# A change to a kernel

A Trainium2 kernel in Tile for eight cores. Each change is traced through the code before it is run; then its result is given, and at the end why.

## The inputs

From the reference program:

~~~python
kernel_name = 'mk_flamingo_gated_d1_seqx_r8_a6b4cd'
~~~

The reference program's inputs, by name, type and shape, before any split over the cores:

~~~text
x: bfloat16 [2, 512, 128]
ctx_1024: bfloat16 [2, 77, 128]
g_xattn: bfloat16 [1]
g_ffn: bfloat16 [1]
L0_xattn_ln_g: bfloat16 [128]
L0_xattn_ln_b: bfloat16 [128]
L0_xattn_cln_g: bfloat16 [128]
L0_xattn_cln_b: bfloat16 [128]
L0_xattn_Wq: bfloat16 [128, 1024]
L0_xattn_Wkv: bfloat16 [128, 128]
L0_xattn_Wo: bfloat16 [1024, 128]
L0_xattn_Wff1: bfloat16 [128, 1024]
L0_xattn_Wff2: bfloat16 [512, 128]
L0_ffn_gate_w: bfloat16 [128, 8]
L0_ffn_gate_b: bfloat16 [8]
L0_ffn_w1: bfloat16 [8, 128, 512]
L0_ffn_w3: bfloat16 [8, 128, 512]
L0_ffn_w2: bfloat16 [8, 512, 128]
~~~

## The kernel

This version passes the check below.

~~~python
from concourse import mybir
import concourse.bass as bass
from concourse.masks import make_identity
ALU = mybir.AluOpType
ACT = mybir.ActivationFunctionType
AX = mybir.AxisListType
BF = mybir.dt.bfloat16
F32 = mybir.dt.float32
ET = mybir.EngineType
NCORES = 8
D = 128
T = 128
J = 77
H = 16
NP = 8
DH = 64
E = 8
FF = 512
EPS = 1e-5
def input_shard_spec():
    return {
        "x": ("core_a", ("core_b", "hbm"), None),
        "ctx_1024": ("core_a", None, None),
    }
def kernel(tc, ins, outs):
    nc = tc.nc
    out = outs[0]
    col = lambda name: ins[name][:].rearrange("(p o) -> p o", o=1)
    V, S, G, P = nc.vector, nc.scalar, nc.gpsimd, nc.tensor
    with (
        tc.tile_pool(name="const", bufs=1) as cp,
        tc.tile_pool(name="work", bufs=1) as wp,
        tc.tile_pool(name="rot", bufs=3) as rp,
        tc.tile_pool(name="ps", bufs=3, space=bass.MemoryType.PSUM) as pp,
        tc.manual_schedule(engines={ET.PE, ET.Activation, ET.DVE, ET.Pool, ET.SP}),
    ):
        def bank(kind, shape, dt=F32):
            return pp.tile(shape, dt, tag=kind, name="ps_" + kind, bufs=2 if kind == "o" else 3)
        def dummy(n, w=512, kind="a"):
            ps = bank(kind, [128, 512])
            for _ in range(n):
                P.matmul(ps[:, 0:w], lhsT=zeros[:, 0:128], rhs=zeros[:, 0:w], start=True, stop=True)
        x = cp.tile([T, D], BF, name="x")
        nc.sync.dma_start(out=x[:], in_=ins["x"][0, :, :])
        ctx = cp.tile([J, D], BF, name="ctx")
        S.dma_start(out=ctx[:], in_=ins["ctx_1024"][0, :, :])
        xv = cp.tile([D, 2], F32, name="xv")
        cvb = cp.tile([D, 2], BF, name="cvb")
        nc.sync.dma_start(out=cvb[:, 0:1], in_=col("L0_xattn_cln_g"))
        nc.sync.dma_start(out=cvb[:, 1:2], in_=col("L0_xattn_cln_b"))
        G.dma_start(out=xv[:, 0:1], in_=col("L0_xattn_ln_g"))
        G.dma_start(out=xv[:, 1:2], in_=col("L0_xattn_ln_b"))
        wq = cp.tile([D, NP, 128], BF, name="wq")
        nc.sync.dma_start(out=wq[:], in_=ins["L0_xattn_Wq"][:, :].rearrange("d (p k) -> d p k", p=NP))
        wkv = cp.tile([D, 4, DH], BF, name="wkv")
        nc.sync.dma_start(out=wkv[:, 1::2, :], in_=ins["L0_xattn_Wkv"][:, :].rearrange("d (t k) -> d t k", t=2))
        wffg = cp.tile([D, FF], BF, name="wffg")
        nc.sync.dma_start(out=wffg[:], in_=ins["L0_xattn_Wff1"][:, FF:2 * FF])
        wffh = cp.tile([D, FF], BF, name="wffh")
        nc.sync.dma_start(out=wffh[:], in_=ins["L0_xattn_Wff1"][:, 0:FF])
        wo = cp.tile([128, 4, 2, D], BF, name="wo")
        nc.sync.dma_start(out=wo[:], in_=ins["L0_xattn_Wo"][:, :].rearrange("(g k c) d -> k g c d", k=128, c=2))
        wff2 = cp.tile([128, 4, D], BF, name="wff2")
        nc.sync.dma_start(out=wff2[:], in_=ins["L0_xattn_Wff2"][:, :].rearrange("(p c) d -> p c d", c=4))
        gate_w = cp.tile([D, E], BF, name="gate_w")
        nc.sync.dma_start(out=gate_w[:], in_=ins["L0_ffn_gate_w"][:, :])
        w1 = [cp.tile([D, 2, FF], BF, name=f"w1_{i}") for i in range(4)]
        w3 = [cp.tile([D, 2, FF], BF, name=f"w3_{i}") for i in range(4)]
        w2 = [cp.tile([128, 2, 4, D], BF, name=f"w2_{i}") for i in range(4)]
        for i in range(4):
            s = slice(2 * i, 2 * i + 2)
            nc.sync.dma_start(out=w1[i][:], in_=ins["L0_ffn_w1"][s, :, :].rearrange("e d f -> d e f"))
            nc.sync.dma_start(out=w3[i][:], in_=ins["L0_ffn_w3"][s, :, :].rearrange("e d f -> d e f"))
            nc.sync.dma_start(out=w2[i][:], in_=ins["L0_ffn_w2"][s, :, :].rearrange("e (p c) d -> p e c d", c=4))
        epsc = cp.tile([128, 2], F32, name="epsc")
        V.memset(epsc[:, 0:1], EPS)
        V.memset(epsc[:, 1:2], EPS * EPS)
        zeros = cp.tile([128, 512], BF, name="zeros")
        V.memset(zeros[:], 0.0)
        dum = cp.tile([128, 4], F32, name="dum")
        S.activation(dum[:, 0:1], epsc[:, 0:1], ACT.Sqrt)
        ident = cp.tile([128, 128], BF, name="ident")
        V.memset(ident[:], 0.0)
        make_identity(nc, ident[:], nomemset=True)
        gts = cp.tile([128, 2], BF, name="gts")
        G.dma_start(out=gts[:, 0:1], in_=ins["g_xattn"][:].rearrange("(o e) -> o e", o=1).broadcast_to([128, 1]))
        G.dma_start(out=gts[:, 1:2], in_=ins["g_ffn"][:].rearrange("(o e) -> o e", o=1).broadcast_to([128, 1]))
        gate_b = cp.tile([128, E], BF, name="gate_b")
        G.dma_start(out=gate_b[:], in_=ins["L0_ffn_gate_b"][:].rearrange("(o e) -> o e", o=1).broadcast_to([128, E]))
        kb = cp.tile([128, 2 * J], BF, name="kb")
        V.memset(wkv[:, 0::2, :], 0.0)
        v1 = wp.tile([J, DH + 1], BF, name="v1")
        V.memset(v1[:, DH:DH + 1], 1.0)
        dummy(7)
        def stats(src, n, name):
            st = rp.tile([n, 6], F32, name=name + "_st", tag=name + "_st")
            V.bn_stats(out=st[:], in_=src)
            mv = rp.tile([n, 2], F32, name=name + "_mv", tag=name + "_mv")
            V.bn_aggr(out=mv[:], in_=st[:])
            sd = rp.tile([n, 1], F32, name=name + "_sd", tag=name + "_sd")
            return mv, sd
        mvx, sdx = stats(x[:], T, "x")
        S.activation(sdx[:], mvx[:, 1:2], ACT.Sqrt, scale=1.0 + EPS, bias=epsc[:, 1:2])
        mvc, sdc = stats(ctx[:], J, "c")
        S.activation(sdc[:], mvc[:, 1:2], ACT.Sqrt, bias=epsc[:J, 0:1])
        S.activation(dum[:, 1:2], epsc[:, 0:1], ACT.Exp)
        rsx = wp.tile([T, 1], F32, name="rsx")
        V.reciprocal(rsx[:], sdx[:])
        z = wp.tile([T, D], BF, name="z")
        V.tensor_scalar(z[:], x[:], mvx[:, 0:1], rsx[:], op0=ALU.subtract, op1=ALU.mult)
        zps = bank("o", [128, T], BF)
        P.transpose(zps[:], z[:], ident[:])
        rsc = wp.tile([J, 1], F32, name="rsc")
        V.reciprocal(rsc[:], sdc[:])
        cn = wp.tile([J, D], BF, name="cn")
        V.tensor_scalar(cn[:], ctx[:], mvc[:, 0:1], rsc[:], op0=ALU.subtract, op1=ALU.mult)
        cps = bank("o", [128, J], BF)
        P.transpose(cps[:], cn[:], ident[:J, :J])
        cv = cp.tile([D, 2], F32, name="cv")
        V.tensor_copy(cv[:], cvb[:])
        xnT = wp.tile([128, T], BF, name="xnT")
        V.tensor_scalar(xnT[:], zps[:], xv[:, 0:1], xv[:, 1:2], op0=ALU.mult, op1=ALU.add)
        cnT = wp.tile([128, J], BF, name="cnT")
        V.tensor_scalar(cnT[:], cps[:], cv[:, 0:1], cv[:, 1:2], op0=ALU.mult, op1=ALU.add)
        qT = [wp.tile([128, 2, T], BF, name=f"qT{g}") for g in range(4)]
        def q_mm(g):
            ps = bank("b" if g == 3 else "a", [128, 2, T])
            for i in range(2):
                P.matmul(ps[:, i, :], lhsT=wq[:, 2 * g + i, :], rhs=xnT[:], start=True, stop=True)
            return ps
        def ff_mm(w):
            ps = bank("o", [128, 4, T])
            for c in range(4):
                P.matmul(ps[:, c, :], lhsT=w[:, c::4], rhs=xnT[:], start=True, stop=True)
            return ps
        nm = [wp.tile([T, 4], BF, name=f"nm{g}") for g in range(4)]
        def sim(g):
            sp = bank("a", [T, 4, J])
            for i in range(2):
                P.matmul(sp[:, 2 * i:2 * i + 2, :].rearrange("t h j -> t (h j)"), lhsT=qT[g][:, i, :], rhs=kb[:], start=True, stop=True)
            return sp
        def simT(g):
            tp = bank("b", [J, 2, 2, T])
            for par in range(2):
                P.matmul(tp[:, par].rearrange("j i t -> j (i t)"), lhsT=kb[:, par * J:(par + 1) * J], rhs=qT[g][:].rearrange("k i t -> k (i t)"), start=(par == 0), stop=False)
            return tp
        def submax(g, tp):
            for par in range(2):
                for i in range(2):
                    h = 2 * i + par
                    P.matmul(tp[:, par, i, :], lhsT=nm[g][:, h:h + 1].broadcast_to([T, J]), rhs=ident[:], start=False, stop=(par == 1 and i == 1))
        def expo(g, tp):
            ex = wp.tile([J, 2, 2, T], BF, name=f"ex{g}")
            S.activation(ex[:].rearrange("j a i t -> j (a i t)"), tp[:].rearrange("j a i t -> j (a i t)"), ACT.Exp)
            return ex
        tg = cp.tile([128, 3], F32, name="tg")
        def av_mm(g, ex):
            ap_ = bank("a", [T, 4, DH + 1])
            for par in range(2):
                for i in range(2):
                    P.matmul(ap_[:, 2 * i + par, :], lhsT=ex[:, par, i, :], rhs=v1[:], start=True, stop=True)
            return ap_
        def recip(ap_):
            rc = rp.tile([T, 4], F32, name="rc", tag="rc")
            V.reciprocal(rc[:], ap_[:, :, DH])
            return rc
        def norm(g, ap_, rc):
            an = wp.tile([T, 4 * DH], BF, name=f"an{g}")
            V.tensor_tensor(an[:].rearrange("t (h k) -> t h k", h=4), ap_[:, :, 0:DH], rc[:].unsqueeze(2).broadcast_to([T, 4, DH]), op=ALU.mult)
            return an
        avT = [wp.tile([128, 2, T], BF, name=f"avT{g}") for g in range(4)]
        def av_tr(g, an):
            ps = bank("o", [128, 2, T], BF)
            for c in range(2):
                P.transpose(ps[:, c, :], an[:, c::2], ident[:])
            return ps
        q_act = (False, True, False, True)
        t_act = (True, True, False, False)
        tile_of = {}
        wkv_f = wkv[:].rearrange("d t k -> d (t k)")
        th, u, hh, s = (wp.tile([128, 4, T], BF, name=n) for n in ("th", "u", "hh", "s"))
        ops_ = None
        def kv(op):
            if op == "k":
                kps = tile_of["k"] = bank("b", [128, 2 * J])
                P.matmul(kps[:, 0:J], lhsT=wkv_f[:, 64:192], rhs=cnT[:], start=True, stop=True)
                P.matmul(kps[:, J:2 * J], lhsT=wkv_f[:, 0:128], rhs=cnT[:], start=True, stop=True)
            elif op == "kb":
                S.activation(kb[:], tile_of["k"][:], ACT.Copy, scale=DH ** -0.5)
            elif op == "v":
                tile_of["v"] = bank("b", [J, DH])
                P.matmul(tile_of["v"][:], lhsT=cnT[:], rhs=wkv[:, 3, :], start=True, stop=True)
            else:
                S.activation(v1[:, 0:DH], tile_of["v"][:], ACT.Identity, scale=tg[:J, 0:1])
        def gates(op):
            if op == "tg":
                S.activation(tg[:, 0:1], gts[:, 0:1], ACT.Tanh)
            elif op == "tg1":
                S.activation(tg[:, 1:2], gts[:, 1:2], ACT.Tanh)
            elif op == "tg2":
                G.tensor_scalar(tg[:, 2:3], tg[:, 0:1], 0.5, None, op0=ALU.mult)
            else:
                S.activation(dum[:, 2:3], epsc[:, 0:1], ACT.Sqrt)
        def glu(op):
            if op == "fg":
                tile_of["fg"] = ff_mm(wffg)
            elif op == "fh":
                tile_of["fh"] = ff_mm(wffh)
            elif op == "th":
                S.activation(th[:], tile_of["fg"][:], ACT.Tanh, scale=0.5)
            elif op == "u":
                V.scalar_tensor_tensor(u[:], th[:], 1.0, tile_of["fg"][:], op0=ALU.add, op1=ALU.mult)
            elif op == "hh":
                S.activation(hh[:], tile_of["fh"][:], ACT.Identity, scale=tg[:, 2:3])
            elif op == "sp":
                G.tensor_tensor(s[:, 0:2, :], u[:, 0:2, :], hh[:, 0:2, :], op=ALU.mult)
            else:
                V.tensor_tensor(s[:, 2:4, :], u[:, 2:4, :], hh[:, 2:4, :], op=ALU.mult)
        def into_x1(op, stop):
            if op == "xa":
                P.matmul(ops_[:, 0:D], lhsT=ident[:], rhs=x[:], start=True, stop=False)
                return
            n = int(op[1])
            for i in range(2):
                if op[0] == "w":
                    lhsT, rhs = avT[n][:, i, :], wo[:, n, i, :]
                else:
                    lhsT, rhs = s[:, 2 * n + i, :], wff2[:, 2 * n + i, :]
                P.matmul(ops_[:, 0:D], lhsT=lhsT, rhs=rhs, start=False, stop=stop and i == 1)
        def attend(kind, g):
            t = tile_of
            if kind == "q":
                t["q", g] = q_mm(g)
            elif kind == "Q":
                if q_act[g]:
                    S.copy(qT[g][:], t["q", g][:])
                else:
                    V.tensor_copy(qT[g][:], t["q", g][:])
            elif kind == "s":
                t["s", g] = sim(g)
            elif kind == "r":
                V.tensor_reduce(out=nm[g][:], in_=t["s", g][:], axis=AX.X, op=ALU.max, negate=True)
            elif kind == "t":
                t["t", g] = simT(g)
            elif kind == "x":
                submax(g, t["t", g])
            elif kind == "e":
                t["e", g] = expo(g, t["t", g])
            elif kind == "a":
                t["a", g] = av_mm(g, t["e", g])
            elif kind == "c":
                t["c", g] = recip(t["a", g])
            elif kind == "n":
                t["n", g] = norm(g, t["a", g], t["c", g])
            elif kind == "p":
                t["p", g] = av_tr(g, t["n", g])
            elif t_act[g]:
                S.copy(avT[g][:], t["p", g][:])
            else:
                V.tensor_copy(avT[g][:], t["p", g][:])
        order = (
            "q1 q2 k Q1 q3 Q2 q0 kb fg Q3 Q0 s1 v t1 th r1 s3 s0 t3 tg r3 x1 v1 tg2 r0 s2 x3 e1 r2 t0 x0 e3 u a1 "
            "t2 e0 x2 c1 a3 fh n1 e2 a0 c3 xa p1 hh c0 a2 n0 c2 T1 n3 p0 sp tg1 n2 w1 T0 p3 sd ld p2 T3 f0 w0 T2 "
            "f1 w3 w2 "
        ).split()
        final = [op for op in order if op[0] in "wf" and op not in ("fg", "fh")][-1]
        for op in order:
            if op in ("k", "kb", "v", "v1"):
                kv(op)
            elif op in ("tg", "tg1", "tg2", "ld"):
                gates(op)
            elif op in ("fg", "fh", "th", "u", "hh", "sp", "sd"):
                glu(op)
            elif op == "xa" or op[0] in "wf":
                if op == "xa":
                    ops_ = bank("b", [T, 512])
                into_x1(op, op == final)
            else:
                attend(op[0], int(op[1]))
        dummy(5)
        mvm, sdm = stats(ops_[:, 0:D], T, "m")
        S.activation(sdm[:], mvm[:, 1:2], ACT.Sqrt, bias=epsc[:, 0:1])
        S.activation(dum[:, 3:4], epsc[:, 0:1], ACT.Silu)
        rsm = wp.tile([T, 1], F32, name="rsm")
        V.reciprocal(rsm[:], sdm[:])
        y = wp.tile([T, D], BF, name="y")
        V.tensor_scalar(y[:], ops_[:, 0:D], mvm[:, 0:1], rsm[:], op0=ALU.subtract, op1=ALU.mult)
        yps = bank("a", [128, T], BF)
        P.transpose(yps[:], y[:], ident[:])
        yT = wp.tile([128, T], BF, name="yT")
        V.tensor_copy(yT[:], yps[:])
        x1 = wp.tile([T, D], F32, name="x1")
        S.copy(x1[:], ops_[:, 0:D])
        lg = wp.tile([T, E], F32, name="lg")
        m8 = wp.tile([T, 8], F32, name="m8")
        hs = wp.tile([T, 1], F32, name="hs")
        tl = wp.tile([T, E], F32, name="tl")
        mk = wp.tile([T, E], F32, name="mk")
        cw = wp.tile([T, E], F32, name="cw")
        aps, bps, sas, hes, outs_e, tmps = {}, {}, {}, {}, {}, {}
        on_pool = (2, 4)
        last = 7
        acc = [x1]
        def up(e, w, store, kind):
            i, r = divmod(e, 2)
            store[e] = bank(kind, [128, 4, T])
            for c in range(4):
                P.matmul(store[e][:, c, :], lhsT=w[i][:, r, c::4], rhs=yT[:], start=True, stop=True)
        def silu(e):
            sas[e] = wp.tile([128, 4, T], BF, name=f"sa{e}")
            S.activation(sas[e][:], aps[e][:], ACT.Silu)
        def copy_b(e):
            bb = wp.tile([128, 4, T], BF, name=f"bb{e}")
            S.copy(bb[:], bps[e][:])
            bps[e] = bb
        def mul(e):
            hes[e] = wp.tile([128, 4, T], BF, name=f"he{e}")
            (G if e in on_pool else V).tensor_tensor(hes[e][:], sas[e][:], bps[e][:], op=ALU.mult)
        def down(e):
            i, r = divmod(e, 2)
            outs_e[e] = bank("a", [T, D])
            for c in range(4):
                P.matmul(outs_e[e][:], lhsT=hes[e][:, c, :], rhs=w2[i][:, r, c, :], start=(c == 0), stop=(c == 3))
        def accum(e):
            nacc = wp.tile([T, D], BF if e == last else F32, name=f"acc{e}")
            V.scalar_tensor_tensor(nacc[:], outs_e[e][:], cw[:, e:e + 1], acc[0][:], op0=ALU.mult, op1=ALU.add)
            acc[0] = nacc
        def scale_out(e):
            tmps[e] = wp.tile([T, D], F32, name=f"tmp{e}")
            S.activation(tmps[e][:], outs_e[e][:], ACT.Identity, scale=cw[:, e:e + 1])
        def accum_pool(e):
            nacc = wp.tile([T, D], F32, name=f"acc{e}")
            G.tensor_tensor(nacc[:], tmps[e][:], acc[0][:], op=ALU.add)
            acc[0] = nacc
        def router(step):
            nonlocal lps
            if step == "lps":
                lps = bank("a", [T, E])
                P.matmul(lps[:], lhsT=yT[:], rhs=gate_w[:], start=True, stop=True)
            elif step == "lg":
                V.tensor_tensor(lg[:], lps[:], gate_b[:], op=ALU.add)
            elif step == "max":
                V.max(out=m8[:], in_=lg[:])
            elif step == "hs":
                G.tensor_scalar(hs[:], m8[:, 0:1], m8[:, 1:2], -0.5, op0=ALU.add, op1=ALU.mult)
            elif step == "mk":
                G.tensor_scalar(mk[:], lg[:], m8[:, 1:2], 0.5, op0=ALU.is_ge, op1=ALU.mult)
            elif step == "mk2":
                G.tensor_scalar(mk[:], mk[:], tg[:, 1:2], None, op0=ALU.mult)
            elif step == "tl":
                S.activation(tl[:], lg[:], ACT.Tanh, bias=hs[:])
            elif step == "cw":
                V.scalar_tensor_tensor(cw[:], tl[:], 1.0, mk[:], op0=ALU.add, op1=ALU.mult)
        lps = None
        plan = (
            "a0 lps a5 s0.0 lg b0 max b5 hs s5.0 m0.0 a4 mk b4 tl mk2 s4.0 a6 m5.0 o0 s6.0 b6 cw a3 "
            "acc0 c4 o5 m6.0 a1 s3.0 b3 m4.0 acc5 b2 s1.0 m3.0 b1 c2 a2 o6 m1.0 s2.0 a7 o4 acc6 s7.0 o3 "
            "m2.0 o1 acc4 t3 b7 acc1 m7.0 p3 o2 o7 acc2 acc7 "
        )
        for op in plan.split():
            if op in ("lps", "lg", "max", "hs", "mk", "mk2", "tl", "cw"):
                router(op)
                continue
            if op.startswith("acc"):
                accum(int(op[3:]))
                continue
            kind, e = op[0], int(op[1])
            if kind == "a":
                up(e, w1, aps, "o")
            elif kind == "b":
                up(e, w3, bps, "b")
            else:
                {"s": silu, "c": copy_b, "m": mul, "o": down, "t": scale_out, "p": accum_pool}[kind](e)
        acc = acc[0]
        every = cp.tile([T, NCORES * D], BF, name="every")
        with tc.collective(replica_groups=[list(range(8))], shared_outs=[every[:]], sems=1) as cc:
            (recv,) = cc.sems
            inc = cc.remote_dma_broadcast_einops(every[:], acc[:], remote_sem=recv, repeat="R (p o) f -> S (R p) (o f)", sizes={"o": 8})
            cc.wait_inc(recv, inc, acquire=[every[:]])
        nc.sync.dma_start(out=out[:, :, :].rearrange("b (p o) d -> (b p) (o d)", o=8), in_=every[:])
~~~

## The check

Each version is built for the chip and then run in the instruction-level simulator with its race detector on. The run must end, and the outputs must be finite and agree with the reference within bounds. A version can fail by a data race, a semaphore race, a deadlock, NaN or inf, wrong values, a read of memory that it has not written, or a refusal by the build. The simulator fills memory that was never written with NaN and refuses most reads of bytes that still belong to an earlier tile. Tile gives a tile its slot at its first write; tiles of one tag take their slots in the order in which the code first writes them, while other ready work may be reordered; a deadlock over slots is found when the kernel is built. The race detector takes semaphore waits and drains, with what follows from them, as order. Queue order serves between TensorE's matmuls and transposes, except in the row-tile case below; on another engine it does not order a compute instruction's write after an earlier compute instruction's read, whatever the distance. It also counts as data races, when nothing orders them, two engines on one PSUM bank and 32-partition quadrant, reads included; two matmuls from different row tiles of one tiling mode into one bank and quadrant; and two Pool instructions in which different Q7 cores both read or both write the same 16 partitions, the cores being counted from each operand's start partition. A wait on an engine's compute instruction covers its earlier compute instructions. Most reads of SBUF or PSUM bytes last written under another tensor's name are refused, padding included.

## Change 1, to the kernel above

~~~diff
--- before.py
+++ after.py
@@ -200,7 +200,7 @@
             elif op == "tg2":
                 G.tensor_scalar(tg[:, 2:3], tg[:, 0:1], 0.5, None, op0=ALU.mult)
             else:
-                S.activation(dum[:, 2:3], epsc[:, 0:1], ACT.Sqrt)
+                S.activation(dum[:, 2:3], epsc[:, 0:1], ACT.Silu)
         def glu(op):
             if op == "fg":
                 tile_of["fg"] = ff_mm(wffg)
@@ -279,10 +279,8 @@
                 attend(op[0], int(op[1]))
         dummy(5)
         mvm, sdm = stats(ops_[:, 0:D], T, "m")
-        S.activation(sdm[:], mvm[:, 1:2], ACT.Sqrt, bias=epsc[:, 0:1])
-        S.activation(dum[:, 3:4], epsc[:, 0:1], ACT.Silu)
-        rsm = wp.tile([T, 1], F32, name="rsm")
-        V.reciprocal(rsm[:], sdm[:])
+        rsm = sdm
+        G.tensor_scalar(rsm[:], mvm[:, 1:2], EPS, -0.5, op0=ALU.add, op1=ALU.pow)
         y = wp.tile([T, D], BF, name="y")
         V.tensor_scalar(y[:], ops_[:, 0:D], mvm[:, 0:1], rsm[:], op0=ALU.subtract, op1=ALU.mult)
         yps = bank("a", [128, T], BF)
~~~

### Trace

1. The diff, line by line.
 - `gates("ld")`: the dummy activation into `dum[:, 2:3]` becomes `ACT.Silu` instead of `ACT.Sqrt`, on ScalarE.
 - Removed: the ScalarE `Sqrt` into `sdm`, the dummy `Silu` into `dum[:, 3:4]`, the `wp` tile `rsm` and `V.reciprocal`.
 - Added: `rsm = sdm`, and a Pool `tensor_scalar` that reads `mvm[:, 1:2]` and writes `sdm`, [128, 1] F32, with immediates EPS and -0.5. `sdm` has tag `m_sd` in the pool `rot`.
 - No PSUM bank, hand-written semaphore or loop count changes.

2. The `ld` line. The source `epsc[:, 0:1]` is written by `V.memset(epsc[:, 0:1], EPS)` at the start. The destination column 2 has no reader. Could a later ScalarE function find the wrong table? After `ld` the order reads `p2 T3 f0 w0 T2 f1 w3 w2`. `t_act = (True, True, False, False)` puts T3 and T2 on VectorE, so ScalarE next runs `S.copy(x1...)`, then the `silu(e)` calls and the `tl` Tanh. The Trainium skill's ScalarE page says that the compiler back end places a load before every activation that needs one, and that copy is in every set. The dummy only sets when a load is paid. Closed.

3. The removed `dum[:, 3:4]`. Does anything read column 3? The writes to `dum` were to columns 0, 1, 2 and 3, and no line takes `dum` as input. An unwritten column that nobody reads does no harm.

4. `sdm` as the output. In `stats`, `sd = rp.tile([n, 1], F32, ..., tag=name + "_sd")` with name "m" is called once, so tag `m_sd` has one tile in three slots. Its first write is now the Pool instruction, on all 128 partitions. The only reader is `V.tensor_scalar(y[:], ops_[:, 0:D], mvm[:, 0:1], rsm[:], ...)`, which takes `rsm[:]` under the same name and tile. Nobody reads it before the write, and no slot is waited for. The alias removes a tile, so space falls.

5. Operands of the Pool instruction. `mvm` is an SBUF tile of `rp`, written by `V.bn_aggr(out=mv[:], in_=st[:])`, which gives mean in column 0 and variance in column 1. Both operands are SBUF, so the rule that Pool cannot touch PSUM holds; `ops_` itself is still read only by VectorE and ScalarE. The scalars are two immediates, and the dtypes are F32 in and out. Is `ALU.pow` accepted on Pool? The Trainium skill does not say. The printed code uses Pool `tensor_scalar` with add, mult and is_ge only, so this point stays open as a small risk of refusal.

6. Order around it. VectorE writes `mvm`, Pool reads it, Pool writes `sdm`, VectorE reads it for `y`. These are plain tile accesses between engines, and Tile places the waits; `manual_schedule` fixes the issue order by the code. On VectorE: bn_stats, bn_aggr, then `y`. On Pool: the `sp` product, then the pow, later `hs`. Neither queue waits on something behind itself: the pow needs only bn_aggr, which needs `ops_`, and that needs `sp` from Pool, issued earlier. No cycle.

7. Pool cores. The neighbour `sp` writes `s[:, 0:2, :]`; the next is `hs`. All operands start at partition 0, so core k keeps partitions 16k to 16k+15 and shares no bytes of another core.

8. Waits lost with the removed block. Formerly ScalarE's `Sqrt` waited on bn_aggr before `S.copy(x1[:], ops_[:, 0:D])`. Could that copy now read the `ops_` bank while VectorE reads it for bn_stats or `y`? Both are accesses to one tile in one bank by two engines, which Tile serializes by bank within a tensor, reads included. The copy comes after `y` in code order, so it waits on `y` directly, and through the queue on bn_stats. It also waits on the last matmul `w2`. The removed wait was not what kept them apart.

9. Values. Before: 1 / sqrt(var + 1e-5). Now: (var + 1e-5) ** -0.5. `op0=add` comes first, then `op1=pow`, with base from the variance and exponent -0.5. The base is at least about 1e-5, so positive: no NaN, no infinity. The result is F32 and multiplies as before in `op1=ALU.mult`. The earlier `stats` calls for x and c keep `Sqrt` with their reciprocals, and `epsc` is still written for them.

10. Weighing. No data race, slot cycle, unwritten read or value change was found. The riskiest new access is VectorE's read of `rsm[:]`, written by Pool; the line `rsm = sdm` makes it the same tile, so Tile sees the dependency. The remaining doubt is whether Pool takes `pow`, which the choice of engine does not settle. The forecast is a pass.

Verdict before the run: it passes the check (chance of passing: 85 in 100).

### Result

The version was refused by the build.

~~~text
AssertionError: tensor_scalar on nc.gpsimd: op0=add and op1=pow must each be one of bypass, add, subtract, mult, max, min, is_equal, is_gt, is_ge, is_le, is_lt, the Pool engine's TENSOR_SCALAR op set (neuron-cc: NCC_IXCG966 "Instruction engine check failed (Pool)"; a bit-vector op pair is a Vector-engine-only form there, NCC_IBIR766). not_equal and the bit-vector ops run on nc.vector.tensor_scalar; divide, pow, mod and abs_max on neither engine's tensor_scalar
~~~

## Trying a fix

Step 5 left open whether Pool takes `pow`; the message settles it. The refused pair is op0=add, op1=pow on nc.gpsimd, which only the added line `G.tensor_scalar(rsm[:], mvm[:, 1:2], EPS, -0.5, ...)` has. The other Pool `tensor_scalar` calls use add, mult and is_ge, all listed. Moving the call to VectorE does not help: the message excludes pow from both engines' `tensor_scalar`. A repair can form (var + EPS) ** -0.5 from listed operations and `V.reciprocal`, so that ScalarE still needs no Sqrt there. Newton's step y * (1.5 - 0.5 * v * y * y) needs only add and mult. It converges when v * y * y starts above 0 and below 3. The start 2 / (sdx + var / sdx) keeps that product at about 1 or less, as an arithmetic mean is never below the geometric one.

~~~diff
--- before.py
+++ after.py
@@ -281,5 +281,15 @@
         mvm, sdm = stats(ops_[:, 0:D], T, "m")
         rsm = sdm
-        G.tensor_scalar(rsm[:], mvm[:, 1:2], EPS, -0.5, op0=ALU.add, op1=ALU.pow)
+        nr = wp.tile([T, 24], F32, name="nr")
+        V.memset(nr[:, 23:24], 1.5)
+        G.tensor_scalar(nr[:, 1:2], mvm[:, 1:2], rsx[:], sdx[:], op0=ALU.mult, op1=ALU.add)
+        V.reciprocal(nr[:, 2:3], nr[:, 1:2])
+        G.tensor_scalar(nr[:, 0:1], mvm[:, 1:2], EPS, -0.5, op0=ALU.add, op1=ALU.mult)
+        G.tensor_scalar(nr[:, 3:4], nr[:, 2:3], 2.0, None, op0=ALU.mult)
+        for k in range(10):
+            j = 3 + 2 * k
+            dst = rsm[:] if k == 9 else nr[:, j + 2:j + 3]
+            G.tensor_scalar(nr[:, j + 1:j + 2], nr[:, j:j + 1], nr[:, j:j + 1], nr[:, 0:1], op0=ALU.mult, op1=ALU.mult)
+            G.tensor_scalar(dst, nr[:, j + 1:j + 2], nr[:, 23:24], nr[:, j:j + 1], op0=ALU.add, op1=ALU.mult)
         y = wp.tile([T, D], BF, name="y")
         V.tensor_scalar(y[:], ops_[:, 0:D], mvm[:, 0:1], rsm[:], op0=ALU.subtract, op1=ALU.mult)
~~~

Every Pool operation that the patch adds is add or mult, so the named refusal goes. All operands are F32 in SBUF from partition 0, and each result has its own column, so no write follows a read of the same bytes. The tile `nr` adds 96 bytes per partition. Ten steps absorb a standard deviation about 30 times larger or smaller than that of `x`; a wider spread would give wrong values. That seems unlikely, and the waits are Tile's. Chance of passing: 86 in 100.

The patched version passed the check.

The run confirms that the build accepts the patched version and that its values stay within bounds; it was not run on a chip. The patch cures the fault for the check: no `pow` remains, and ScalarE still takes no `Sqrt` there. It gives up the single instruction: 23 Pool `tensor_scalar` calls, a VectorE `memset` and a VectorE `reciprocal` now form the root. The range of about 30 in standard deviation was not tested by itself.

## Why change 1 failed

The deciding rule comes from the build's message: both ALU ops of a Pool `tensor_scalar` must be in the Pool engine's op set, and `pow` is not. Before the change the root was a ScalarE `ACT.Sqrt` followed by `V.reciprocal`, so no power went through a `tensor_scalar`, and the kernel's Pool `tensor_scalar` calls used only listed ops.

On a chip. The build refuses this version, so no program exists and nothing reaches a chip.

The trace in hindsight. Step 5 reached the deciding question, "Is `ALU.pow` accepted on Pool?", and left it "open as a small risk of refusal". Step 10 then weighed that as little against a pass. The calls that it cited lent `pow` no support, since none of them uses it. The printed hint was that the original code takes `ACT.Sqrt` and then `V.reciprocal`, and uses `pow` nowhere; that called for a much larger doubt.

Step 9 worked out the value of an operation whose legality was still unsettled. Step 8 holds: Tile's serialization by bank keeps the `ops_` readers apart, and the copy's wait on VectorE's `y` covers bn_stats, which is earlier in VectorE's queue.

To carry over. When a change moves arithmetic onto a Pool `tensor_scalar`, check each ALU op against the set that the builder accepts there; `pow` is refused there and, by the message, on the Vector engine's `tensor_scalar` too.
